# A change to a kernel

A Trainium2 kernel in raw Bass. Each change is traced through the code before it is run; then its result is given, and at the end why.

## The inputs

The reference program's inputs, by name, type and shape:

~~~text
L0_attn_x: float32 [4, 1024, 128]
L0_attn_in_proj_w: float32 [512, 128]
L0_attn_A_log: float32 [256, 16]
L0_attn_B_mat: float32 [256, 16]
L0_attn_C_mat: float32 [256, 16]
L0_attn_out_proj_w: float32 [128, 256]
L0_attn_ln_w: float32 [128]
L0_attn_ln_b: float32 [128]
L0_ffn_gate_w: float32 [128, 8]
L0_ffn_gate_b: float32 [8]
L0_ffn_w1: float32 [8, 128, 256]
L0_ffn_b1: float32 [8, 256]
L0_ffn_w2: float32 [8, 256, 128]
L0_ffn_b2: float32 [8, 128]
L1_attn_Wq: float32 [8, 128, 128]
L1_attn_Wk: float32 [8, 128, 128]
L1_attn_Wv: float32 [8, 128, 128]
L1_ffn_router_w: float32 [64, 128]
L1_ffn_correction_bias: float32 [64]
L1_ffn_up_w: float32 [64, 128, 64]
L1_ffn_down_w: float32 [64, 64, 128]
L1_ffn_shared_up_w: float32 [128, 256]
L1_ffn_shared_down_w: float32 [256, 128]
L2_attn_in_proj_w: float32 [512, 128]
L2_attn_conv_w: float32 [256, 1, 4]
L2_attn_conv_b: float32 [256]
L2_attn_x_proj_w: float32 [33, 256]
L2_attn_A_log: float32 [16]
L2_attn_D: float32 [256]
L2_attn_out_proj_w: float32 [128, 256]
L2_ffn_router_w: float32 [8, 128]
L2_ffn_W1: float32 [8, 128, 512]
L2_ffn_b1: float32 [8, 512]
L2_ffn_W2: float32 [8, 512, 128]
L2_ffn_b2: float32 [8, 128]
L3_attn_W_qkvb: float32 [3088, 128]
L3_attn_W_o: float32 [128, 1024]
L3_attn_ln_g: float32 [128]
L3_attn_ln_b: float32 [128]
L3_ffn_gate_w: float32 [128, 8]
L3_ffn_experts: float32 [8, 128, 128]
~~~

## The kernel

This version passes the check below. Parts that the changes do not touch are left out, as marked.

~~~python
import concourse.bass as bass
from concourse import mybir
from contextlib import ExitStack
F32 = mybir.dt.float32
BF16 = mybir.dt.bfloat16
U32 = mybir.dt.uint32
ALU = mybir.AluOpType
ACT = mybir.ActivationFunctionType
AX = mybir.AxisListType
P = 128
BATCH, SEQ, C = 4, 1024, 128
T = BATCH * SEQ
NT = T // P
# ... lines 14 to 19 left out
class Chain:
    def __init__(self, eng, sem, base=0):
        self.eng, self.sem, self.base, self.n = eng, sem, base, 0
    def link(self, ins):
        self.n += 1
        ins.then_inc(self.sem, 1)
        self.eng.wait_ge(self.sem, self.base + self.n)
def bcast(ap, n):
    return ap.unsqueeze(len(ap.shape)).to_broadcast(list(ap.shape) + [n])
class Stage:
    def __init__(self, nc, name):
        self.nc, self.name, self.ctx, self.sems = nc, name, ExitStack(), []
    def __enter__(self):
        return self
    def __exit__(self, *a):
        self.ctx.close()
        self.nc.clear_and_free_semaphores(self.sems)
        self.nc.all_engine_barrier()
    def sb(self, name, shape, dt=F32):
        return self.ctx.enter_context(self.nc.sbuf_tensor(f"{self.name}_{name}", shape, dt))
    def ps(self, name, shape=(P, 512), dt=F32):
        return self.ctx.enter_context(self.nc.psum_tensor(f"{self.name}_{name}", list(shape), dt))
    def sem(self, name):
        self.sems.append(self.nc.alloc_semaphore(f"{self.name}_{name}"))
        return self.sems[-1]
class Norm:
    def __init__(self, nc, s, X, XN, XT, ident, banks):
        self.nc, self.X, self.XN, self.XT, self.ident, self.banks = nc, X, XN, XT, ident, banks
# ... lines 48 to 100 left out
def mixer_and_top2(nc, X, XN, XT, ident, x_dram, in_proj_w, A_log, B_mat, C_mat, out_proj_w, ln_w, ln_b, gate_w, gate_b, w1, b1, w2, b2):
    DI, DS = B_mat.shape
# ... lines 103 to 107 left out
    HT = H // P
    NH = E * HT
# ... lines 110 to 114 left out
    LAST_TURN, NORM_IN, PROJECT, MIXED, GATES, STD, TURN_IN, LOGITS, EXP, REACH, SPREAD_W = 1, 2, 4, 9, 10, 13, 15, 18, 21, 20, 27
# ... lines 116 to 130 left out
    with Stage(nc, "mix") as s:
# ... lines 132 to 143 left out
        S, G = (s.sb(n, [P, NSEG, SEQ]) for n in ("S", "G"))
# ... lines 145 to 164 left out
        lg, ex, rank, tmp = (s.sb(n, [P, TPB, E]) for n in ("lg", "ex", "rank", "tmp"))
# ... lines 166 to 171 left out
        pj, po, ph = ([s.ps(f"{n}{k}") for k in range(2)] for n in ("pj", "po", "ph"))
        acc, tr = s.ps("acc"), s.ps("tr")
        w_in, c_in, w_mm, w_copied, exp_ready, pj_mm, pj_used, scanned, y_ready = (s.sem(n) for n in (
            "w_in", "c_in", "w_mm", "w_copied", "exp_ready", "pj_mm", "pj_used", "scanned", "y_ready"))
        reach_ready, most_ready, out_mm, x_added, ch, fix, apart = (s.sem(n) for n in (
# ... lines 177 to 187 left out
        with nc.Block() as block:
# ... lines 189 to 220 left out
            def _(pe):
# ... lines 222 to 318 left out
                for k in range(CT):
                    last = nc.tensor.transpose(pj[1][:, k * P:(k + 1) * P], wo[:, k * P:(k + 1) * P], ident[:])
# ... lines 321 to 488 left out
            def _(dve):
                c = Chain(dve, ch)
                tt, ts, stt, redu = nc.vector.tensor_tensor, nc.vector.tensor_scalar, nc.vector.scalar_tensor_tensor, nc.vector.tensor_reduce
                def correct(b, k, d):
# ... lines 493 to 496 left out
                    L = limS[:].rearrange("p k d -> p (k d)")[:, bass.ds(n, 1)]
# ... lines 498 to 511 left out
                def reaches(b):
                    dve.sem_inc(scanned, 1)
                    c.link(redu(mx[:], S[:], AX.X, ALU.max, apply_absolute_value=True))
                    for dr in range(2):
                        last = tt(reach[:, dr * CT:(dr + 1) * CT], absB[:], mx[:, dr * CT:(dr + 1) * CT].to_broadcast([P, CT, DS]), ALU.mult)
# ... lines 517 to 621 left out
                for d in range(DS):
                    last = nc.vector.memset(bit[:, :, d:d + 1], float(1 << d))
# ... lines 624 to 654 left out
def relu_attention(nc, X, XN, XT, ident, Wq, Wk, Wv):
# ... lines 656 to 662 left out
    with Stage(nc, "attn") as s:
# ... lines 664 to 686 left out
        with nc.Block() as block:
            @block.sync
            def _(sp):
                for dst, src in ((wq, Wq), (wk, Wk), (wv, Wv)):
                    sp.dma_start(dst[:], src.rearrange("h e d -> e h d")).then_inc(w_in, 16)
# ... lines 692 to 709 left out
            def _(pe):
                pe.wait_ge(w_in, 48)
                for h in range(H):
                    nc.tensor.matmul(sc[h // 4][:, (h % 4) * C:(h % 4 + 1) * C], wq[:, h], wk[:, h], start=True, stop=True)
                    last = nc.tensor.transpose(sc[2 + h // 4][:, (h % 4) * C:(h % 4 + 1) * C], wv[:, h], ident[:])
# ... lines 715 to 820 left out
def moe_grouped(nc, X, XN, XT, ident, router_w, bias, up_w, down_w, shared_up, shared_down):
    E, I = router_w.shape[0], up_w.shape[2]
    G, TOPG, K = 8, 4, 8
# ... lines 824 to 836 left out
    with Stage(nc, "grp") as s:
# ... lines 838 to 846 left out
        m1, m2, cnt, rank, tmp = (s.sb(n, [P, TPG, G]) for n in ("m1", "m2", "cnt", "rank", "tmp"))
# ... lines 848 to 855 left out
        ph, lx, po, tr = ([s.ps(f"{n}{k}") for k in range(2)] for n in ("ph", "lx", "po", "tr"))
# ... lines 857 to 859 left out
        up_mm, relu_done, sq_done, h_done, down_mm, o_copied, tr_mm, x_added, ch = (s.sem(n) for n in (
# ... lines 861 to 864 left out
        with nc.Block() as block:
# ... lines 866 to 889 left out
            def _(pool):
                nc.gpsimd.memset(reset[:], 1.0).then_inc(made, 1)
                pool.wait_ge(made, 1)
                nc.gpsimd.memset(reset[:, :, 0:1], 0.0).then_inc(made, 1)
# ... lines 894 to 998 left out
            def _(dve):
# ... lines 1000 to 1003 left out
                def flat(a):
                    return a[:].rearrange("p t g -> p (t g)")
# ... lines 1006 to 1093 left out
def selective_scan(nc, X, XN, XT, ident, in_proj_w, conv_w, conv_b, x_proj_w, A_log, D, out_proj_w):
    DI, TAPS = conv_w.shape[0], conv_w.shape[2]
    CT = DI // P
    N = A_log.shape[0]
    PAD = TAPS - 1
    L = 64
# ... lines 1100 to 1103 left out
    ROW = 1 + 2 * N
    with Stage(nc, "ssm") as s:
# ... lines 1106 to 1118 left out
        after = s.sb("after", [P, P])
# ... lines 1120 to 1150 left out
        G = s.sb("G", [P, 2, GROUP])
# ... lines 1152 to 1156 left out
        acc = s.ps("acc")
# ... lines 1158 to 1167 left out
        E_ready, EB_ready, bc_mm, G_ready, sum_mm, Mt_ready, y_mm, y_ready, out_mm, x_added, ch, ach = (s.sem(n) for n in (
# ... lines 1169 to 1173 left out
        with nc.Block() as block:
            @block.sync
            def _(sp):
                sp.dma_start(wi[:], in_proj_w.rearrange("(k p) c -> p k c", p=P)).then_inc(w_in, 16)
                sp.dma_start(wx[:], x_proj_w).then_inc(w_in, 16)
                sp.dma_start(wo[:], out_proj_w).then_inc(w_in, 16)
                sp.dma_start(cw[:], conv_w.rearrange("(k p) a t -> p k (a t)", p=P)).then_inc(c_in, 16)
                sp.dma_start(cbias[:], conv_b.rearrange("(k p) -> p k", p=P)).then_inc(c_in, 16)
                sp.dma_start(Ds[:], D.rearrange("(k p) -> p k", p=P)).then_inc(c_in, 16)
                sp.dma_start(negA[:], A_log.rearrange("(a n) -> a n", a=1).to_broadcast([P, N])).then_inc(c_in, 16)
                for k in range(P // N):
                    sp.dma_start(negArow[k * N:(k + 1) * N], A_log.rearrange("(n a) -> n a", a=1)).then_inc(c_in, 16)
            @block.gpsimd
            def _(pool):
# ... lines 1188 to 1211 left out
                for part in range(3):
                    pool.wait_ge(made, 19 + 4 * part)
                    for h in range(HALF):
                        base = -(h * 4 * N + part * N)
                        nc.gpsimd.affine_select(out=selC[:, :, h * L:(h + 1) * L], in_=selC[:, :, h * L:(h + 1) * L], compare_op=ALU.not_equal, fill=1.0,
                                                base=base, pattern=[[-1, N], [0, L]], channel_multiplier=1).then_inc(made, 1)
                        nc.gpsimd.affine_select(out=selR[:, h], in_=selR[:, h], compare_op=ALU.not_equal, fill=1.0,
                                                base=base, pattern=[[0, P // N], [-1, N]], channel_multiplier=1).then_inc(made, 1)
# ... lines 1220 to 1242 left out
            def _(pe):
# ... lines 1244 to 1246 left out
                for k in range(CT):
                    nc.tensor.transpose(pj[1][:, k * P:(k + 1) * P], wo[:, k * P:(k + 1) * P], ident[:])
                    last = nc.tensor.transpose(sm[:, k * P:k * P + ROW], wx[:, k * P:(k + 1) * P], ident[0:ROW, 0:ROW])
# ... lines 1250 to 1255 left out
                def project(b):
                    for n in range(8):
# ... lines 1258 to 1263 left out
                        at = b * SEQ + half * GROUP
# ... lines 1265 to 1468 left out
            def _(dve):
# ... lines 1470 to 1546 left out
                def mask(b):
# ... lines 1548 to 1550 left out
                    tt(Mt[:].rearrange("p i (h t) -> p i h t", h=HALF), acc[:].rearrange("p (i t) -> p i t", t=L).unsqueeze(2).to_broadcast([P, TPB, HALF, L]),
                       le[:].rearrange("p (h t) -> p h t", h=HALF).unsqueeze(1).to_broadcast([P, TPB, HALF, L]), ALU.mult).then_inc(Mt_ready, 1)
                def back(b):
                    par = b % 2
                    for k in range(CT):
                        for g in range(2):
                            m = b * 4 + k * 2 + g
                            at = slice(g * GROUP, (g + 1) * GROUP)
                            dve.wait_ge(y_mm, m + 1)
                            stt(yt[:, k, at], xc[:, par, k, at], Ds[:, k:k + 1], tp[g][:], ALU.mult, ALU.add).then_inc(yt_half, 1)
# ... lines 1561 to 1563 left out
                    for half in range(2):
                        t0 = b * TPB + half * TPG
                        tt(X[:, t0:t0 + TPG], pj[half][:].rearrange("p (t c) -> p t c", c=C), X[:, t0:t0 + TPG], ALU.add).then_inc(x_added, 1)
# ... lines 1567 to 1578 left out
def capacity_route(nc, X, XN, XT, ident, router_w, idx, rows, capacity, prefetch):
    E = router_w.shape[0]
    with Stage(nc, "route") as s:
        rw = s.sb("rw", [E, C])
        rwT = s.sb("rwT", [P, E])
        lg, ex, rank, tmp, hot = (s.sb(n, [P, NT, E]) for n in ("lg", "ex", "rank", "tmp", "hot"))
        hot16 = s.sb("hot16", [P, NT, E], BF16)
        red, prob, keep = (s.sb(n, [P, NT, 1]) for n in ("red", "prob", "keep"))
        pb = s.sb("pb", [P, T])
        before = s.sb("before", [P, P])
# ... lines 1589 to 1607 left out
        ahead_ready, cnt_mm, cnt_ready, cntT_mm, ch = (s.sem(n) for n in (
# ... lines 1609 to 1611 left out
        with nc.Block() as block:
            @block.sync
            def _(sp):
                sp.dma_start(rw[:], router_w).then_inc(rw_in, 16)
                prefetch(sp)
            @block.gpsimd
            def _(pool):
                nc.gpsimd.memset(steep[:], 100.0).then_inc(steep_made, 1)
                nc.gpsimd.memset(before[:], LEAST).then_inc(made, 1)
                nc.gpsimd.iota(number[:], pattern=[[P, NT]], base=(E - 1) * capacity, channel_multiplier=1).then_inc(made, 1)
                for e in range(E):
                    nc.gpsimd.memset(first[:, e:e + 1], float((e - 1) * capacity)).then_inc(made, 1)
                pool.wait_ge(made, 2 + E)
                nc.gpsimd.affine_select(out=before[:], in_=before[:], compare_op=ALU.is_gt, fill=0.0, base=0,
                                        pattern=[[1, P]], channel_multiplier=-1).then_inc(made, 1)
            @block.tensor
            def _(pe):
# ... lines 1629 to 1642 left out
                for i in range(NT):
# ... lines 1644 to 1646 left out
                    nc.tensor.transpose(bank[2 + g % 2][:, k * P:(k + 1) * P], prob[:, i].to_broadcast([P, P]), ident[:]).then_inc(pb_mm, 1)
# ... lines 1648 to 1663 left out
            def _(act):
# ... lines 1665 to 1674 left out
                for g in range(NG):
                    act.wait_ge(pb_mm, TPG * (g + 1))
                    nc.scalar.activation(pb[:, g * GROUP:(g + 1) * GROUP], bank[2 + g % 2][:], ACT.Copy).then_inc(pb_ready, 1)
                act.wait_ge(steep_made, 1)
                act.wait_ge(pb_ready, NG)
                for n, i in enumerate(ON_ACT):
# ... lines 1681 to 1684 left out
                    nc.scalar.activation(sign[:], pb[:], ACT.Sign, bias=prob[:, i], scale=-1.0).then_inc(sign_ready, 1)
# ... lines 1686 to 1696 left out
            def _(dve):
# ... lines 1698 to 1703 left out
                tt(lg[:], lg[:], red[:].to_broadcast([P, NT, E]), ALU.subtract).then_inc(shifted, 1)
                dve.wait_ge(exp_ready, 1)
                c.link(redu(red[:], ex[:], AX.X, ALU.add))
                nc.vector.reciprocal(prob[:], red[:]).then_inc(prob_ready, 1)
# ... lines 1708 to 1715 left out
                for i in range(NT):
                    a, b, p_i, to = i * P, (i + 1) * P, prob[:, i], ahead_of(i)
                    if i in ON_ACT:
                        wait_free(dve, i, ON_ACT)
                        stt(to[:, a:b], pb[:, a:b], p_i, before[:], ALU.subtract, ALU.is_lt).then_inc(diag_ready, 1)
# ... lines 1721 to 1726 left out
                    stt(to[:, a:b], pb[:, a:b], p_i, before[:], ALU.subtract, ALU.is_lt).then_inc(ahead_ready, 1)
# ... lines 1728 to 1741 left out
def moe_capacity(nc, X, XN, XT, ident, router_w, W1, b1, W2, b2):
    E, F = W1.shape[0], W1.shape[2]
    KT = F // P
    CAP = -(-T * 5 // (E * 4))
    TPE = CAP // P
    ROWS = (E - 1) * CAP
# ... lines 1748 to 1750 left out
    UNITS = [(0, g * TPG, TPG) for g in range(NG)]
# ... lines 1752 to 1754 left out
    with Stage(nc, "cap") as s:
# ... lines 1756 to 1764 left out
        def prefetch(sp):
            sp.dma_start(w1[:], W1.rearrange("e c f -> c e f")).then_inc(w_in, 16)
# ... lines 1767 to 1770 left out
            sp.dma_start(xs_dram[0:ROWS].rearrange("(a p) c -> p a c", p=P), zero[:]).then_inc(cleared, 16)
        with nc.Block() as block:
            @block.gpsimd
            def _(pool):
                nc.gpsimd.memset(zero[:], 0.0).then_inc(zeroed, 1)
                nc.gpsimd.iota(unused[:], pattern=[[P, (E - 1) * TPE]], base=T, channel_multiplier=1).then_inc(zeroed, 1)
                pool.wait_ge(zeroed, 2)
                nc.gpsimd.tensor_copy(zero[:, :, C], unused[:]).then_inc(zeroed, 1)
        capacity_route(nc, X, XN, XT, ident, router_w, idx, rows, CAP, prefetch)
        with Stage(nc, "experts") as s1:
# ... lines 1781 to 1794 left out
            def wait_stored(eng, U):
                if U < ND:
                    eng.wait_ge(stored[U % 4], 16 * (U // 4 + 1))
                else:
                    eng.wait_ge(put[U % 4], 16 * sum(n for V, (e, a, n) in enumerate(UNITS[:U + 1]) if V >= ND and V % 4 == U % 4))
            with nc.Block() as block:
                @block.gpsimd
                def _(pool):
                    pool.wait_ge(cleared, 16)
                    for i in range(NT):
                        nc.gpsimd.indirect_dma_start(xs_dram, bass.IndirectOffsetOnAxis(ap=idx[:, i:i + 1], axis=0), rows[:, i], None).then_inc(sent, 16)
                    pool.wait_ge(sent, 16 * NT)
                    for U in range(ND - 4, ND):
                        wait_stored(pool, U)
                    for U in range(ND, NU):
                        e, a, n = UNITS[U]
                        pool.wait_ge(place_ready, e)
                        pool.wait_ge(yo_ready, U + 1)
                        for t in range(n):
                            nc.gpsimd.indirect_dma_start(y_dram, bass.IndirectOffsetOnAxis(ap=place[:, e - 1, a + t:a + t + 1], axis=0),
                                                         yo[:, U % 4, t], None).then_inc(put[U % 4], 16)
                @block.sync
                def _(sp):
# ... lines 1818 to 1822 left out
                    def store(U):
                        e, a, n = UNITS[U]
                        r0 = a * P
                        sp.wait_ge(yo_ready, U + 1)
                        sp.dma_start(y_dram[r0:r0 + n * P].rearrange("(a p) c -> p a c", p=P), yo[:, U % 4, 0:n]).then_inc(stored[U % 4], 16)
# ... lines 1828 to 1837 left out
                    for g in range(NG):
                        r0 = g * GROUP
                        sp.dma_start(XN[:, g * TPG:(g + 1) * TPG], y_dram[r0:r0 + GROUP].rearrange("(a p) c -> p a c", p=P)).then_inc(back_in[g], 16)
# ... lines 1841 to 1892 left out
                def _(act):
                    act.wait_ge(w_in, 64)
                    for U, (e, a, n) in enumerate(UNITS):
                        for k in range(KT):
                            act.wait_ge(up_mm, U * KT + k + 1)
                            if k == 0 and U >= 2:
                                act.wait_ge(dn_mm, U - 1)
                            nc.scalar.activation(h[:, U % 2, k, 0:n * P], up[k % 2][:, 0:n * P], ACT.Relu,
                                                 bias=b1s[:, e * KT + k:e * KT + k + 1]).then_inc(relu_done, 1)
                        act.wait_ge(dn_mm, U + 1)
                        if U >= 2:
                            act.wait_ge(bk_mm, U - 1)
                        nc.scalar.activation(yT[:, U % 2, 0:n * P], dn[U % 2][:, 0:n * P], ACT.Identity, bias=b2s[:, e:e + 1]).then_inc(yT_ready, 1)
# ... lines 1906 to 1934 left out
def delta_rule(nc, X, XN, XT, ident, W_qkvb, W_o, ln_g, ln_b, gate_w, gates):
    S = BATCH
    D_ = 64
    NH = W_o.shape[1] // D_
    F = 2 * D_
    XP = D_ + 2
    JT = SEQ // P
    HQ = 4
    HD = NH * D_
    EPS = 1e-5
    SCALE = 1.0 / D_ ** 0.5
    UNIT_ROW = (0, 8, 13, 7)
    GROUPS, where = [], {}
    for s_ in range(S):
# ... lines 1949 to 1955 left out
    NORM = 16
    ROWS = NORM + 2 * S
    with Stage(nc, "delta") as s:
        wE = s.sb("wE", [P, 2, NH, XP])
        wv = s.sb("wv", [P, HD])
        wbT = s.sb("wbT", [P, NH])
        dots = s.sb("dots", [P, ROWS, JT, NH])
        h_dram = nc.dram_tensor("delta_h", [P, NT, C], F32).ap()
        h_out, h_in = s.sem("h_out"), s.sem("h_in")
        woT = s.sb("woT", [P, HD // P, C])
        with Stage(nc, "wload") as s1:
# ... lines 1967 to 1976 left out
            with nc.Block() as block:
                @block.sync
                def _(sp):
                    for part in range(3):
                        for h2 in range(2):
                            src = rows[:, part * D_:(part + 1) * D_, :].rearrange("(a g) o m -> g o a m", g=2)[h2]
                            sp.dma_start(wn[h2 * D_:(h2 + 1) * D_, part], src).then_inc(w_in, 16)
                    sp.dma_start(wbn[:], rows[:, 3 * D_, :]).then_inc(w_in, 16)
                    sp.dma_start(wo_n[:], W_o).then_inc(w_in, 16)
                    sp.dma_start(offset[:], ln_b.rearrange("(a c) -> a c", a=1).to_broadcast([P, C])).then_inc(offset_in, 16)
                    sp.wait_ge(norm.xn_ready, NT)
                    sp.dma_start(h_dram, XN[:]).then_inc(h_out, 16)
                @block.tensor
                def _(pe):
                    pe.wait_ge(w_in, 128)
                    for part in range(3):
                        for a in range(NCH):
                            last = nc.tensor.transpose(pw[part * 2 + a // 4][:, (a % 4) * P:(a % 4 + 1) * P], wn[:, part, a], ident[:])
                    nc.tensor.transpose(pw[6][:, 0:NH], wbn[:], ident[0:NH, 0:NH]).then_inc(w_mm, 1)
                    for a in range(NCH):
                        if a == 4:
                            pe.wait_ge(w_copied, 7)
                        last = nc.tensor.transpose(pw[7 if a < 4 else 0][:, (a % 4) * P:(a % 4 + 1) * P], wo_n[:, a * P:(a + 1) * P], ident[:])
                        if a % 4 == 3:
                            last.then_inc(w_mm, 1)
                    for g in range(NG):
                        norm.turn(pe, g)
                @block.scalar
                def _(act):
# ... lines 2006 to 2016 left out
                    nc.scalar.activation(wbT[:], pw[6][:, 0:NH], ACT.Copy).then_inc(w_copied, 1)
# ... lines 2018 to 2024 left out
                def _(dve):
                    norm.vector(dve)
                @block.gpsimd
                def _(pool):
                    pool.wait_ge(offset_in, 16)
                    for g in range(NG):
                        pool.wait_ge(norm.xn_ready, (g + 1) * TPG)
                        x = X[:, g * TPG:(g + 1) * TPG]
                        nc.gpsimd.tensor_tensor(x, x, offset[:].unsqueeze(1).to_broadcast([P, TPG, C]), ALU.add).then_inc(x_moved, 1)
                    pool.wait_ge(x_moved, NG)
        XTj = XT[:].rearrange("p (t j n) -> p t j n", t=S, j=JT)
        with Stage(nc, "dots") as s1:
# ... lines 2037 to 2043 left out
            UNITS = [(hq, rows) for hq in range(2) for rows in (FOLDED, SUMMED)]
            NU = len(UNITS)
            PB = 3
            ON_VECTOR = (3, 2)
# ... lines 2048 to 2059 left out
            def product(I, u, p):
                hq, rows = UNITS[u]
                s_, r0, i0, n = rows[p]
                hs = slice(hq * HQ, (hq + 1) * HQ)
                a0 = 2 * s_ + 1 + i0
                key = g[:, I % 2, 2 * s_:2 * s_ + 1, hs].to_broadcast([P, n, HQ, F])
# ... lines 2066 to 2075 left out
            with nc.Block() as block:
                @block.gpsimd
                def _(pool):
                    pool.wait_ge(h_out, 16)
                    for I in range(NI):
                        for u, p in PARTS:
                            s_, r0, i0, n = UNITS[u][1][p]
                            pool.wait_ge(g_ready, NF * I + 2 * s_ + 1 + i0 + n)
                            if p == 0:
                                wait_slot(pool, I, u)
                            dst, a, key = product(I, u, p)
                            nc.gpsimd.tensor_tensor(dst, a, key, ALU.mult).then_inc(pp_ready, 1)
# ... lines 2088 to 2122 left out
                def _(act):
# ... lines 2124 to 2131 left out
                    def clip(I, u, p):
                        wait_product(act, I, u, p)
                        s_, r0, i0, n = UNITS[u][1][p]
                        v_ = slot[(I * NU + u) % SLOTS][:, r0 + i0:r0 + i0 + n].rearrange("p n h f -> p (n h f)")
                        nc.scalar.activation(v_, v_, ACT.Relu).then_inc(relu_done, 1)
                    def sums(I, u, p):
# ... lines 2138 to 2142 left out
                        s_, r0, i0, n = rows[p]
                        for r in range(r0 + i0, r0 + i0 + n):
                            for h in range(HQ):
                                h0 = hh * HH + hq * HQ + h
                                v_ = slot[(I * NU + u) % SLOTS][:, r, h]
                                ins = nc.scalar.activation(v_, v_, ACT.Relu, accum_out=dots[:, 8 + r, j, h0:h0 + 1])
                        if p == 2:
                            ins.then_inc(summed, 1)
                    def keep_key(I):
                        hq, rows = UNITS[ON_VECTOR[0]]
                        s_ = rows[ON_VECTOR[1]][0]
                        act.wait_ge(g_ready, NF * I + 2 * s_ + 1)
                        if I:
                            act.wait_ge(vp_ready, I)
                        nc.scalar.activation(key_p[:].rearrange("p (h f) -> p h f", h=HQ), g[:, I % 2, 2 * s_, hq * HQ:(hq + 1) * HQ], ACT.Copy).then_inc(key_ready, 1)
# ... lines 2158 to 2184 left out
                def _(dve):
# ... lines 2186 to 2203 left out
                    def norms(I):
# ... lines 2205 to 2208 left out
                        redu(dots[:, NORM:NORM + NF, j, hh * HH:(hh + 1) * HH], g[:, I % 2], AX.X, ALU.add, apply_absolute_value=True).then_inc(n_ready, 1)
                    def collect(I, u):
# ... lines 2211 to 2216 left out
                        redu(dots[:, 0:8, j, h0:h0 + HQ], fold[:].rearrange("p (n h f) -> p n h f", h=HQ, f=FW),
# ... lines 2218 to 2221 left out
                    for I in range(NI):
# ... lines 2223 to 2229 left out
                        dst, a, key = product(I, *ON_VECTOR)
                        dve.wait_ge(key_ready, I + 1)
                        tt(dst, a, key_p[:].rearrange("p (a h f) -> p a h f", a=1, h=HQ).to_broadcast(list(a.shape)), ALU.mult).then_inc(vp_ready, 1)
                        norms(I + 1)
                    collect(NI - 1, 2)
# ... lines 2235 to 2330 stand in the diff
            lT = s1.sb("lT", [P, 2, HD // P, P])
            pv = [s1.ps(f"pv{k}") for k in range(2)]
            pt = [[s1.ps(f"pt{k}{h}") for h in range(2)] for k in range(2)]
            po, tr = s1.ps("po"), s1.ps("tr")
# ... lines 2335 to 2341 left out
            logits = po[:, GROUP - NT * E:].rearrange("p (i e) -> p i e", e=E)
            gw_in, logits_mm = s1.sem("gw_in"), s1.sem("logits_mm")
            affine_in, consts, diag_ready, ach, turned, xnT_ready, y_mm, y_taken, xt_ready, fch = (s1.sem(n) for n in (
                "affine_in", "consts", "diag_ready", "act_chain", "turned", "xnT_ready", "y_mm", "y_taken", "xt_ready", "factor_chain"))
# ... lines 2346 to 2352 stand in the diff
            v_mm, v_ready, acc_first, part_ready, added, acc_ready, t_mm, lT_ready, out_mm, x_done = (s1.sem(n) for n in (
                "v_mm", "v_ready", "acc_first", "part_ready", "added", "acc_ready", "t_mm", "lT_ready", "out_mm", "x_done"))
            NPART = S * (S - 1) // 2
            with nc.Block() as block:
                @block.tensor
                def _(pe):
# ... lines 2359 to 2366 left out
                    def sums(j, t):
# ... lines 2368 to 2371 left out
                        for a in range(HD // P):
                            ins = nc.tensor.transpose(pt[t % 2][a // 4][:, (a % 4) * P:(a % 4 + 1) * P],
                                                      acc[:, n % 2].rearrange("p h d -> p (h d)")[:, a * P:(a + 1) * P], ident[:])
                        ins.then_inc(t_mm, 1)
                    def gate(n):
                        j = due(n, GATES)
# ... lines 2378 to 2382 left out
                    def project(n):
# ... lines 2384 to 2394 left out
                        for a in range(HD // P):
                            nc.tensor.matmul(po[:, 0:C], lT[:, n % 2, a], woT[:, a], start=(a == 0), stop=False)
                        nc.tensor.matmul(po[:, 0:C], ident[:], XN[:, t * JT + j], start=False, stop=True).then_inc(out_mm, 1)
# ... lines 2398 to 2401 left out
                    def late(n):
                        j = due(n, TURN_2)
# ... lines 2404 to 2407 left out
                        j = due(n, TURN)
# ... lines 2409 to 2412 left out
                        j = due(n, GAIN)
                        if j is not None:
                            pe.wait_ge(xnT_ready, j + 1)
                            for t in range(S):
                                y = tr[:, t * P:(t + 1) * P]
# ... lines 2418 to 2423 stand in the diff
                    pe.wait_ge(diag_ready, 1)
                    pe.wait_ge(gw_in, 16)
                    for j in range(JT):
                        for t in range(S):
# ... lines 2428 to 2435 left out
                def _(act):
# ... lines 2437 to 2444 left out
                    def finish(n):
# ... lines 2446 to 2449 left out
                        nc.scalar.activation(XN[:, t * JT + j], po[:, 0:C], ACT.Copy, accum_out=total[:, 0, t:t + 1]).then_inc(x_done, 1)
                    def statistics(j, second, src):
                        c.link(nc.scalar.activation(negm[:, second], total[:, second], ACT.Copy, scale=-1.0 / C))
                        for t in range(S):
                            ins = nc.scalar.activation(square[:, t], src[:, t * JT + j], ACT.Square, bias=negm[:, second, t:t + 1],
                                                       accum_out=spread[:, second, t:t + 1])
                        c.link(ins)
                        nc.scalar.activation(dev[:, second], spread[:, second], ACT.Sqrt, bias=eps[:], scale=1.0 / C).then_inc(std_ready[second], 1)
                    def normalise(j, second, src):
                        act.wait_ge(factors_ready[second], j + 1)
                        for t in range(S):
                            ins = nc.scalar.activation(XN[:, t * JT + j], src[:, t * JT + j], ACT.Identity,
                                                       bias=move[:, second, t:t + 1], scale=rstd[:, second, t:t + 1])
                        ins.then_inc(normed[second], 1)
                    def late(n):
                        j = due(n, NORM_2)
                        if j is not None:
                            normalise(j, 1, X)
                        j = due(n, TURN_2)
                        if j is not None:
                            act.wait_ge(turned, 2 * j + 2)
                            nc.scalar.activation(XTj[:, :, j], tr[:].rearrange("p (t n) -> p t n", t=S), ACT.Copy).then_inc(xt_ready, 1)
                        j = due(n, STATS)
# ... lines 2473 to 2479 stand in the diff
                        if j is not None:
                            act.wait_ge(turned, 2 * j + 1)
                            nc.scalar.activation(xnT[:], tr[:], ACT.Copy).then_inc(xnT_ready, 1)
                        j = due(n, GAIN)
                        if j is not None:
                            act.wait_ge(y_mm, j + 1)
                            for t in range(S):
                                ins = nc.scalar.activation(X[:, t * JT + j], tr[:, t * P:(t + 1) * P], ACT.Copy, accum_out=total[:, 1, t:t + 1])
                            ins.then_inc(y_taken, 1)
# ... lines 2489 to 2494 stand in the diff
                    for j in range(JT):
                        for t in range(S):
                            n = j * S + t
                            act.wait_ge(t_mm, n + 1)
# ... lines 2499 to 2505 left out
                            late(n)
                    for n in range(NN, LAST + S):
                        finish(n - 1)
                        late(n)
# ... lines 2510 to 2515 stand in the diff
                def _(pool):
                    nc.gpsimd.memset(eps[:], LN_EPS).then_inc(consts, 1)
                @block.vector
# ... lines 2519 to 2530 stand in the diff
                    for j in range(JT):
                        for t in range(S):
                            n = j * S + t
# ... lines 2534 to 2536 left out
                            ins = tt(acc[:, n % 2], v[:, j % 2, 0], bcast(alpha[:, t, 0, j], D_), ALU.mult)
# ... lines 2538 to 2540 left out
                            for r in range(1, t + 1):
                                tt(part[:, r - 1], v[:, j % 2, r], bcast(alpha[:, t, r, j], D_), ALU.mult).then_inc(part_ready, 1)
                            for r in range(1, t + 1):
# ... lines 2544 to 2549 left out
                                ins = tt(acc[:, n % 2], acc[:, n % 2], part[:, r - 1], ALU.add)
# ... lines 2551 to 2556 left out
def sinkhorn_places(nc, ident, v, chosen, place, order_b, number, experts, w, w_in):
# ... lines 2558 to 2561 left out
    ROWS = BATCH * E
    EIGHT = 8
    with Stage(nc, "sink") as s:
# ... lines 2565 to 2570 left out
        left = s.sb("left", [ROWS, 2, SEQ])
        best = s.sb("best", [ROWS, TAKEN])
        spot = s.sb("spot", [ROWS, TAKEN], U32)
        spot_f = s.sb("spot_f", [ROWS, TAKEN])
        vt = [s.ps(f"vt{h}") for h in range(2)]
        sums_, ct = s.ps("sums"), s.ps("chosenT")
        made, own_ready, sums_mm, vt_mm, left_ready, spot_ready, chosen_mm = (s.sem(n) for n in (
            "made", "own_ready", "sums_mm", "vt_mm", "left_ready", "spot_ready", "chosen_mm"))
        best_ready, vp_ready, chosen_ready, ch = (s.sem(n) for n in ("best_ready", "vp_ready", "chosen_ready", "vector_chain"))
        with nc.Block() as block:
            @block.sync
            def _(sp):
                sp.dma_start(w[:], experts.rearrange("e c f -> c e f")).then_inc(w_in, 16)
            @block.gpsimd
            def _(pool):
                nc.gpsimd.memset(ones[:], 1.0).then_inc(made, 1)
                for e in range(E):
                    nc.gpsimd.memset(number[:, e:e + 1], e + 1.0).then_inc(made, 1)
            @block.tensor
            def _(pe):
                pe.wait_ge(made, 1)
                for it in range(ITERS):
                    pe.wait_ge(own_ready, it + 1)
                    nc.tensor.matmul(sums_[:, 0:ROWS], ones[:], own_sum[:].rearrange("p b e -> p (b e)"), start=True, stop=True).then_inc(sums_mm, 1)
                pe.wait_ge(vp_ready, 1)
                for t in range(TPB):
                    ins = nc.tensor.transpose(vt[t // TPG][0:ROWS, (t % TPG) * P:(t % TPG + 1) * P], vp[:, t].rearrange("p b e -> p (b e)"), ident[:])
                    if t % TPG == TPG - 1:
                        ins.then_inc(vt_mm, 1)
                pe.wait_ge(spot_ready, 1)
                nc.tensor.transpose(ct[:, 0:ROWS], spot_f[:], ident[0:ROWS, 0:ROWS]).then_inc(chosen_mm, 1)
            @block.scalar
            def _(act):
                for h in range(2):
                    act.wait_ge(vt_mm, h + 1)
                    nc.scalar.activation(left[:, 0, h * GROUP:(h + 1) * GROUP], vt[h][0:ROWS, :], ACT.Copy).then_inc(left_ready, 1)
            @block.vector
            def _(dve):
                c = Chain(dve, ch)
                tt, ts, redu = nc.vector.tensor_tensor, nc.vector.tensor_scalar, nc.vector.tensor_reduce
                v4 = v[:].rearrange("p (b t) e -> p b t e", b=BATCH)
                for it in range(ITERS):
                    redu(own_sum[:], v[:].rearrange("p (b t) e -> p b e t", b=BATCH), AX.X, ALU.add).then_inc(own_ready, 1)
                    dve.wait_ge(sums_mm, it + 1)
                    c.link(nc.vector.reciprocal(col[:], sums_[:, 0:ROWS].rearrange("p (b e) -> p b e", e=E)))
                    c.link(tt(v4, v4, col[:].unsqueeze(2).to_broadcast([P, BATCH, TPB, E]), ALU.mult))
                    c.link(redu(row[:], v[:], AX.X, ALU.add))
                    c.link(nc.vector.reciprocal(row[:], row[:]))
# ... lines 2619 to 2621 left out
                c.link(nc.vector.tensor_tensor_scan(place[:], ones[:, 0:1].to_broadcast([P, SEQ]), ones[:, 0:1].to_broadcast([P, SEQ]),
# ... lines 2623 to 2638 left out
                nc.vector.tensor_copy(chosen[:], ct[:, 0:ROWS]).then_inc(chosen_ready, 1)
                dve.wait_ge(chosen_ready, 1)
def sinkhorn_experts(nc, X, XN, XT, ident, out_dram, v, experts):
    E = experts.shape[0]
    EPB = GROUP // C
    SETS = 3
    TPB = SEQ // P
    ROWS = BATCH * E
# ... lines 2647 to 2649 left out
    with Stage(nc, "exp") as s:
        w = s.sb("w", [P, E, C])
        w_in = s.sem("w_in")
        chosen = s.sb("chosen", [P, ROWS])
# ... lines 2654 to 2660 left out
        key, taken = (s.sb(n, [P, NT, E]) for n in ("key", "taken"))
        rowm = s.sb("rowm", [P, NT, 1])
        rk = s.ps("rank")
        po = [[s.ps(f"po{k}{h}") for h in range(E // EPB)] for k in range(SETS)]
        out_mm, vec_added, part_ready, pool_added, ch, fold, x_out, hit_ready, rank_mm, coef_ready = (s.sem(n) for n in (
            "out_mm", "vec_added", "part_ready", "pool_added", "vector_chain", "fold", "x_out", "hit_ready", "rank_mm", "coef_ready"))
        with nc.Block() as block:
            @block.sync
            def _(sp):
                for g in range(NG):
                    sp.wait_ge(vec_added, (g + 1) * TPG // 2)
                    sp.wait_ge(pool_added, (g + 1) * TPG // 2)
                    sp.dma_start(out_dram[:, g * TPG:(g + 1) * TPG], X[:, g * TPG:(g + 1) * TPG]).then_inc(x_out, 16)
                sp.wait_ge(x_out, 16 * NG)
# ... lines 2675 to 2707 left out
            def _(act):
                for k in range(NT // 2):
                    i = 2 * k + 1
                    act.wait_ge(coef_ready, i // TPB + 1)
                    act.wait_ge(out_mm, i + 1)
                    if k >= 2:
                        act.wait_ge(pool_added, k - 1)
                    for e in range(E):
                        ins = nc.scalar.activation(part[:, k % 2, e * C:(e + 1) * C], po[i % SETS][e // EPB][:, (e % EPB) * C:(e % EPB + 1) * C],
                                                   ACT.Identity, scale=coef[:, i, e:e + 1])
                    ins.then_inc(part_ready, 1)
            @block.gpsimd
            def _(pool):
                c = Chain(pool, fold)
                for k in range(NT // 2):
                    i = 2 * k + 1
                    pool.wait_ge(part_ready, k + 1)
                    w_ = E * C // 2
                    while w_ >= C:
                        c.link(nc.gpsimd.tensor_tensor(part[:, k % 2, 0:w_], part[:, k % 2, 0:w_], part[:, k % 2, w_:2 * w_], ALU.add))
                        w_ //= 2
                    nc.gpsimd.tensor_tensor(X[:, i], X[:, i], part[:, k % 2, 0:C], ALU.add).then_inc(pool_added, 1)
            @block.vector
            def _(dve):
# ... lines 2732 to 2738 left out
                def coefficients(b):
# ... lines 2740 to 2748 left out
                    tt(coef[:, own], key[:, own], v[:, own], ALU.mult).then_inc(coef_ready, 1)
# ... lines 2750 to 2772 left out
        XN = s.sb("xn", [P, NT, C])
        XT = s.sb("xt", [P, T])
# ... lines 2775 to 2781 left out
            def _(pool):
                nc.gpsimd.memset(ident[:], 0.0).then_inc(made, 1)
                pool.wait_ge(made, 1)
                nc.gpsimd.affine_select(out=ident[:], in_=ident[:], compare_op=ALU.not_equal, fill=1.0, base=0,
                                        pattern=[[-1, P]], channel_multiplier=1).then_inc(made, 1)
                pool.wait_ge(made, 2)
# ... lines 2788 to 2817 left out
~~~

## The check

Each version is built for the chip and then run in the instruction-level simulator with its race detector on. The run must end, and the outputs must be finite and agree with the reference within bounds. A version can fail by a data race, a semaphore race, a deadlock, NaN or inf, wrong values, a read of memory that it has not written, or a refusal by the build. The simulator fills memory that was never written with NaN and refuses most reads of bytes that still belong to an earlier tile.

## Change 1, to the kernel above

~~~diff
--- before.py
+++ after.py
@@ -2235,96 +2235,12 @@
                     dve.wait_ge(d_ready, 2 * NI)
                     dve.wait_ge(n_ready, NI)
         alpha = s.sb("alpha", [P, S, S, JT, NH])
-        with Stage(nc, "alg") as s1:
+        with Stage(nc, "out") as s1:
             W1 = JT * NH
-            beta = s1.sb("beta", [P, S, W1])
-            kd = s1.sb("kd", [P, S, W1])
-            den = s1.sb("den", [P, S, W1])
+            beta, kd, den = (s1.sb(n, [P, S, W1]) for n in ("beta", "kd", "den"))
             m = s1.sb("m", [P, S, S, W1])
-            tmp = s1.sb("tmp", [P, W1])
-            acc = s1.sb("acc", [P, W1])
-            pb = s1.ps("pb")
-            b_mm, b_ready, ch = s1.sem("b_mm"), s1.sem("b_ready"), s1.sem("vector_chain")
-            with nc.Block() as block:
-                @block.sync
-                def _(sp):
-                    sp.dma_start(XN[:], h_dram).then_inc(h_in, 16)
-                @block.tensor
-                def _(pe):
-                    for i in range(NT):
-                        last = nc.tensor.matmul(pb[:, i * NH:(i + 1) * NH], XT[:, i * P:(i + 1) * P], wbT[:], start=True, stop=True)
-                    last.then_inc(b_mm, 1)
-                @block.scalar
-                def _(act):
-                    act.wait_ge(b_mm, 1)
-                    nc.scalar.activation(beta[:].rearrange("p t w -> p (t w)"), pb[:], ACT.Sigmoid).then_inc(b_ready, 1)
-                @block.vector
-                def _(dve):
-                    c = Chain(dve, ch)
-                    tt, ts = nc.vector.tensor_tensor, nc.vector.tensor_scalar
-                    dve.wait_ge(b_ready, 1)
-                    c.link(nc.vector.memset(alpha[:], 0.0))
-                    def d(*key):
-                        return dots[:, where[key]].rearrange("p j h -> p (j h)")
-                    def mul(out, a, b):
-                        c.link(tt(out, a, b, ALU.mult))
-                    def add(out, a, b):
-                        c.link(tt(out, a, b, ALU.add))
-                    rows_ = dots[:, NORM:ROWS].rearrange("p t j h -> p (t j h)")
-                    c.link(nc.vector.reciprocal(rows_, rows_))
-                    def flat(rows_):
-                        return rows_.rearrange("p t j h -> p t (j h)")
-                    def scale_groups(of_queries, of_keys, keys):
-                        for step in range(2):
-                            for t0, n, s_, isq, r0 in GROUPS:
-                                rows_ = flat(dots[:, r0:r0 + 2 * n - 1:2])
-                                by = (of_queries if isq else of_keys)[:, t0:t0 + n] if step == 0 else keys[:, s_:s_ + 1].to_broadcast([P, n, W1])
-                                ins = tt(rows_, rows_, by, ALU.mult)
-                                ins.then_inc(ch, 1)
-                            c.n += len(GROUPS)
-                            dve.wait_ge(ch, c.base + c.n)
-                    nk = flat(dots[:, NORM:ROWS:2])
-                    nq = flat(dots[:, NORM + 1:ROWS:2])
-                    scale_groups(nq, nk, nk)
-                    c.link(nc.vector.memset(kd[:, 0], 1.0))
-                    for t in range(1, S):
-                        if t == 1:
-                            c.link(nc.vector.tensor_copy(kd[:, 1], d("k", 1, 0)))
-                        else:
-                            add(kd[:, t], d("k", t, 0), d("k", t, 1))
-                            if t == 3:
-                                add(kd[:, t], kd[:, t], d("k", t, 2))
-                    for t in range(S):
-                        if t == 0:
-                            c.link(nc.vector.tensor_copy(den[:, 0], d("q", 0, 0)))
-                        else:
-                            add(den[:, t], d("q", t, 0), d("q", t, 1))
-                            for s_ in range(2, t + 1):
-                                add(den[:, t], den[:, t], d("q", t, s_))
-                    mul(beta[:], beta[:], kd[:])
-                    c.link(ts(kd[:], kd[:], EPS, None, ALU.add))
-                    c.link(nc.vector.reciprocal(kd[:], kd[:]))
-                    c.link(ts(den[:], den[:], EPS, None, ALU.add))
-                    c.link(nc.vector.reciprocal(den[:], den[:]))
-                    c.link(ts(den[:], den[:], SCALE, None, ALU.mult))
-                    scale_groups(den, kd, kd)
-                    for t in range(S):
-                        c.link(nc.vector.tensor_copy(m[:, t, t], beta[:, t]))
-                        for r in range(t):
-                            mul(acc[:], d("k", t, r), m[:, r, r])
-                            for s_ in range(r + 1, t):
-                                mul(tmp[:], d("k", t, s_), m[:, s_, r])
-                                add(acc[:], acc[:], tmp[:])
-                            mul(acc[:], acc[:], beta[:, t])
-                            c.link(ts(m[:, t, r], acc[:], -1.0, None, ALU.mult))
-                    for t in range(S):
-                        for r in range(t + 1):
-                            a = alpha[:, t, r].rearrange("p j h -> p (j h)")
-                            mul(a, d("q", t, r), m[:, r, r])
-                            for s_ in range(r + 1, t + 1):
-                                mul(tmp[:], d("q", t, s_), m[:, s_, r])
-                                add(a, a, tmp[:])
-        with Stage(nc, "out") as s1:
+            tmp, low = s1.sb("tmp", [P, W1]), s1.sb("low", [P, W1])
+            b_mm, b_ready, ch = s1.sem("b_mm"), s1.sem("b_ready"), s1.sem("algebra_chain")
             v = s1.sb("v", [P, 2, S, NH, D_])
             acc = s1.sb("acc", [P, 2, NH, D_])
             part = s1.sb("part", [P, S - 1, NH, D_])
@@ -2346,7 +2262,7 @@
             std_ready, factors_ready, normed = ([s1.sem(f"{n}{k}") for k in range(2)] for n in ("std_ready", "factors_ready", "normed"))
             NN = JT * S
             LAST = NN + 9
-            STATS, NORM, TURN, GAIN, NORM_2, TURN_2, GATES = 4, 7, 8, 9, 11, 12, 13
+            STATS, NORM_1, TURN, GAIN, NORM_2, TURN_2, GATES = 4, 7, 8, 9, 11, 12, 13
             def due(n, at):
                 j, k = divmod(n - at, S)
                 return j if k == 0 and 0 <= j < JT else None
@@ -2418,6 +2334,9 @@
                                 nc.tensor.matmul(y, xnT[:, t * P:(t + 1) * P], diag[:], start=True, stop=False)
                                 ins = nc.tensor.matmul(y, ident[:], X[:, t * JT + j], start=False, stop=True)
                             ins.then_inc(y_mm, 1)
+                    for i in range(NT):
+                        last = nc.tensor.matmul(po[:, i * NH:(i + 1) * NH], XT[:, i * P:(i + 1) * P], wbT[:], start=True, stop=True)
+                    last.then_inc(b_mm, 1)
                     for t in range(S):
                         values(0, t)
                     pe.wait_ge(h_in, 16)
@@ -2473,7 +2392,7 @@
                         if j is not None:
                             act.wait_ge(x_done, S * (j + 1))
                             statistics(j, 0, XN)
-                        j = due(n, NORM)
+                        j = due(n, NORM_1)
                         if j is not None:
                             normalise(j, 0, XN)
                         j = due(n, TURN)
@@ -2489,6 +2408,8 @@
                             act.wait_ge(y_taken, j + 1)
                             statistics(j, 1, X)
                     c = Chain(act, ach)
+                    act.wait_ge(b_mm, 1)
+                    nc.scalar.activation(beta[:].rearrange("p t w -> p (t w)"), po[:], ACT.Sigmoid).then_inc(b_ready, 1)
                     act.wait_ge(consts, 1)
                     for t in range(S):
                         take(0, t)
@@ -2510,6 +2431,7 @@
                     act.wait_ge(xt_ready, JT)
                 @block.sync
                 def _(sp):
+                    sp.dma_start(XN[:], h_dram).then_inc(h_in, 16)
                     sp.dma_start(gain[:], ln_g.rearrange("(c a) -> c a", a=1)).then_inc(affine_in, 16)
                     sp.dma_start(gw[:], gate_w).then_inc(gw_in, 16)
                 @block.gpsimd
@@ -2519,12 +2441,77 @@
                 def _(dve):
                     tt = nc.vector.tensor_tensor
                     def factors(n):
-                        for second, at in enumerate((NORM, NORM_2)):
+                        for second, at in enumerate((NORM_1, NORM_2)):
                             j = due(n, at)
                             if j is not None:
                                 dve.wait_ge(std_ready[second], j + 1)
                                 c.link(nc.vector.reciprocal(rstd[:, second], dev[:, second]))
                                 tt(move[:, second], negm[:, second], rstd[:, second], ALU.mult).then_inc(factors_ready[second], 1)
+                    def algebra():
+                        c = Chain(dve, ch)
+                        ts = nc.vector.tensor_scalar
+                        def d(*key):
+                            return dots[:, where[key]].rearrange("p j h -> p (j h)")
+                        def mul(out, a, b):
+                            c.link(tt(out, a, b, ALU.mult))
+                        def add(out, a, b):
+                            c.link(tt(out, a, b, ALU.add))
+                        rows_ = dots[:, NORM:ROWS].rearrange("p t j h -> p (t j h)")
+                        c.link(nc.vector.reciprocal(rows_, rows_))
+                        def flat(rows_):
+                            return rows_.rearrange("p t j h -> p t (j h)")
+                        def scale_groups(of_queries, of_keys, keys):
+                            for step in range(2):
+                                for t0, n, s_, isq, r0 in GROUPS:
+                                    rows_ = flat(dots[:, r0:r0 + 2 * n - 1:2])
+                                    by = (of_queries if isq else of_keys)[:, t0:t0 + n] if step == 0 else keys[:, s_:s_ + 1].to_broadcast([P, n, W1])
+                                    ins = tt(rows_, rows_, by, ALU.mult)
+                                    ins.then_inc(ch, 1)
+                                c.n += len(GROUPS)
+                                dve.wait_ge(ch, c.base + c.n)
+                        nk = flat(dots[:, NORM:ROWS:2])
+                        nq = flat(dots[:, NORM + 1:ROWS:2])
+                        scale_groups(nq, nk, nk)
+                        c.link(nc.vector.memset(kd[:, 0], 1.0))
+                        for t in range(1, S):
+                            if t == 1:
+                                c.link(nc.vector.tensor_copy(kd[:, 1], d("k", 1, 0)))
+                            else:
+                                add(kd[:, t], d("k", t, 0), d("k", t, 1))
+                                if t == 3:
+                                    add(kd[:, t], kd[:, t], d("k", t, 2))
+                        for t in range(S):
+                            if t == 0:
+                                c.link(nc.vector.tensor_copy(den[:, 0], d("q", 0, 0)))
+                            else:
+                                add(den[:, t], d("q", t, 0), d("q", t, 1))
+                                for s_ in range(2, t + 1):
+                                    add(den[:, t], den[:, t], d("q", t, s_))
+                        dve.wait_ge(b_ready, 1)
+                        mul(beta[:], beta[:], kd[:])
+                        c.link(ts(kd[:], kd[:], EPS, None, ALU.add))
+                        c.link(nc.vector.reciprocal(kd[:], kd[:]))
+                        c.link(ts(den[:], den[:], EPS, None, ALU.add))
+                        c.link(nc.vector.reciprocal(den[:], den[:]))
+                        c.link(ts(den[:], den[:], SCALE, None, ALU.mult))
+                        scale_groups(den, kd, kd)
+                        for t in range(S):
+                            c.link(nc.vector.tensor_copy(m[:, t, t], beta[:, t]))
+                            for r in range(t):
+                                mul(low[:], d("k", t, r), m[:, r, r])
+                                for s_ in range(r + 1, t):
+                                    mul(tmp[:], d("k", t, s_), m[:, s_, r])
+                                    add(low[:], low[:], tmp[:])
+                                mul(low[:], low[:], beta[:, t])
+                                c.link(ts(m[:, t, r], low[:], -1.0, None, ALU.mult))
+                        for t in range(S):
+                            for r in range(t + 1):
+                                a = alpha[:, t, r].rearrange("p j h -> p (j h)")
+                                mul(a, d("q", t, r), m[:, r, r])
+                                for s_ in range(r + 1, t + 1):
+                                    mul(tmp[:], d("q", t, s_), m[:, s_, r])
+                                    add(a, a, tmp[:])
+                    algebra()
                     c = Chain(dve, fch)
                     dve.wait_ge(affine_in, 16)
                     nc.vector.tensor_scalar(diag[:], ident[:], gain[:], None, ALU.mult).then_inc(diag_ready, 1)
~~~

### Trace

1. The hunks, in order.
   - Allocations: stage "alg" disappears and its buffers `beta, kd, den, m, tmp` move into stage "out". Its `acc` becomes `low`, its bank `pb` is dropped, and `b_mm, b_ready, ch` become semaphores of "out". The `memset(alpha[:], 0.0)` goes, as does the early `wait_ge(b_ready, 1)`.
   - Constants: local `NORM` (7) becomes `NORM_1`.
   - PE: NT matmuls into `po` with `b_mm`, ahead of `values(0, t)`.
   - ACT: `due(n, NORM)` becomes `due(n, NORM_1)`, and a Sigmoid of `po` into `beta` is added ahead of the `consts` wait.
   - SP: the load of `XN` from `h_dram` goes first in the "out" block.
   - DVE: `NORM_1` in `factors`; `algebra()` runs before the `diag` write.

2. Shapes. `pt` holds HD//P transposes at four per bank over two banks, and `logits` sits at the tail of `po`. JT = 1024/128 = 8, NT = 32, S = 4. The Sigmoid writes `beta`, S*W1 = 4*8*NH = 32*NH columns, from all 512 columns of `po`, so NH is 16. The matmuls write columns i*16 to i*16+16, the last being 496 to 512, so every column read has been written. Column i*NH + h with i = t*JT + j matches `p (t w)` with w = (j h).

3. PSUM count. `pv` takes 2 banks, `pt` 4, `po` 1 and `tr` 1, which makes 8. No bank is added because `pb` is replaced by `po`. Each matmul has start=True and stop=True; by the Trainium skill's PSUM page that clears bits over the bank, not data, and no group stays open across them. The 32 products stand.

4. SBUF growth. `beta`, `kd` and `den` are 4*128*4 = 2 KiB each, `m` is 8 KiB, and `tmp` and `low` are 0.5 KiB each: 15 KiB in all. The visible large residents are X, XN, XT at 48 KiB, `wE` about 8.25, `wv` 4, `dots` 24*8*16*4 = 12, `woT` 4, `alpha` 8, `v` 32, `acc` 8, `part` 12 and `lT` 8. With the growth that is near 159 KiB, against about 208 usable. The "out" buffers of the left-out lines cannot be totalled, but the visible names `xnT`, `square` and `diag` are of small tile size. A refusal for space is unlikely.

5. Does any later PE write to `po` overtake the Sigmoid's read? Writers are `po[:, 0:C]` in `project` and the logits at GATES = 13 or later. The first waits of `project` are left out, but its operand `lT` follows the `t_mm` transposes, which read `acc`. DVE writes `acc` from `alpha`, and `alpha` is computed after `dve.wait_ge(b_ready, 1)`. ACT also reaches its `act.wait_ge(t_mm, n + 1)` only after the Sigmoid in its FIFO. `b_ready` is attached to the Sigmoid, so the chain Sigmoid, DVE algebra, `acc`, PE transpose, `project` orders the overwrite. The logits come later on PE. Meanwhile `values(0, t)` has `pv` as its banks, so ACT reading `po` does not meet PE there.

6. Does dropping the zeroing of `alpha` leave NaN to be read? Writes in `algebra`: for t = 0, r = 0; t = 1, r = 0, 1; t = 3, r = 0 to 3. Reads: `alpha[:, t, 0, j]` and `alpha[:, t, r, j]` with `for r in range(1, t + 1)`. For t = 0 only r = 0 is read; for t = 3, r = 0 to 3. The triangle r > t is not read in the printed lines. Within a write, `mul(a, ...)` stores before `add(a, a, tmp[:])`, and `c.link` waits on each.

7. Is `m` written before it is read? For t = 0, `m[:, 0, 0]` is copied. For t = 1, r = 0 reads `m[:, 0, 0]` and writes `m[:, 1, 0]`. For t = 3, r = 1 reads `m[1][1]` and `m[2][1]`, both from earlier t. In the output loop s_ runs r+1 to t, all below or on the diagonal. `kd[:, 0]` is memset and 1 to 3 are filled; `den` 0 to 3 are filled before the EPS add. `beta` is first touched by DVE after `wait_ge(b_ready, 1)`; everything before it uses `dots`, `kd` and `den` only. The moved wait still covers its only consumer.

8. Which `NORM` does `algebra` see? It slices `dots[:, NORM:ROWS]` at call time. A value of 7 would have sliced rows 7 to 24. With the rename, `NORM = 16` of the function's head remains, ROWS = 24, and the slice covers 8 norm rows: `nk` takes 16, 18, 20, 22 and `nq` 17, 19, 21, 23. Printed users of the schedule constant, `late` on ACT and `factors`, use `NORM_1`. Whether a left-out line still names the old constant cannot be seen; PE's printed `late` uses TURN_2, TURN and GAIN.

9. Are the other Python names intact? `acc` in "out" is the [P, 2, NH, D_] tile and `algebra` uses `low`, so no clash arises. `c` inside `algebra` is local with semaphore `ch`; the outer `c = Chain(dve, fch)` is bound before any printed call of `factors`. `tt` is defined above `algebra`, and `ts` within it. Semaphore `ch` starts at 0 with base 0. In `scale_groups`, each of the len(GROUPS) instructions adds 1, `c.n` grows by the same number, and the wait asks for the total. Only DVE increments it, and no wait can be met by a foreign increment.

10. Are the DVE pairs without a wait safe? Inside `scale_groups` the groups of one step have no wait between them, but each works on its own `r0` rows; the two steps are separated by the wait. The norm rows used as multipliers are at 16 and above and were completed by the linked reciprocal. The GROUPS definition is partly left out, yet the routine itself is moved without alteration. The last `alpha` write is linked, so later reads follow completion.

11. Is `XN` safe with its load now in the same block? SP increments `h_in` by 16 once; PE has `pe.wait_ge(h_in, 16)` ahead of `project`. ACT first writes `XN` in `finish`, in a routine that drains `po` after the matmul that reads XN, and `statistics` waits `x_done`. `algebra` and the beta matmuls do not touch XN. `h_dram` is complete: pool waited `h_out` in "dots", ahead of the stage barrier. `h_in` belongs to the outer stage and outlives the block.

12. Is `XT` rewritten under the beta matmuls? ACT writes `XTj` only after `turned`, which rises from PE instructions issued after those matmuls; the Trainium skill's TensorE page states that MATMULs complete in program order. `wbT` was made in an earlier stage.

13. Can the start deadlock? PE reaches `b_mm` with no new wait. ACT waits `b_mm`, which needs PE only. Then `consts` comes from pool. DVE waits `b_ready`, then `affine_in` from SP. PE at `values(0, t)` may need `v_ready` from ACT, which is past the Sigmoid by then. `diag_ready` follows `algebra`, whose only foreign wait is `b_ready`. No cycle appears.

14. Weighing. No printed line gives a fault. The riskiest new access is the reuse of `po`, closed by `dve.wait_ge(b_ready, 1)` ahead of everything that leads to `project`. The second is the shared name `NORM`, closed by `NORM_1`. The third is the missing zero fill, closed by `for r in range(1, t + 1)`. Residual doubt is for name or size clashes in left-out lines. The forecast is a pass.

Verdict before the run: it passes the check (chance of passing: 88 in 100).

### Result

The version passed the check.

## Why change 1 passed

A near version produced NaN or inf:

~~~text
NonfiniteError: delta_dots has 1 nonfinite elements, 0.002034505208333333%
~~~

From that version to this one:

~~~diff
--- before.py
+++ after.py
@@ -2263,5 +2263,5 @@
             NN = JT * S
             LAST = NN + 9
-            STATS, NORM, TURN, GAIN, NORM_2, TURN_2, GATES = 4, 7, 8, 9, 11, 12, 13
+            STATS, NORM_1, TURN, GAIN, NORM_2, TURN_2, GATES = 4, 7, 8, 9, 11, 12, 13
             def due(n, at):
                 j, k = divmod(n - at, S)
@@ -2393,5 +2393,5 @@
                             act.wait_ge(x_done, S * (j + 1))
                             statistics(j, 0, XN)
-                        j = due(n, NORM)
+                        j = due(n, NORM_1)
                         if j is not None:
                             normalise(j, 0, XN)
@@ -2442,5 +2442,5 @@
                     tt = nc.vector.tensor_tensor
                     def factors(n):
-                        for second, at in enumerate((NORM, NORM_2)):
+                        for second, at in enumerate((NORM_1, NORM_2)):
                             j = due(n, at)
                             if j is not None:
~~~

The easiest place to break was the name `NORM`. `delta_rule` sets `NORM = 16` for the norm rows of `dots`. In the old "alg" stage the algebra ran before the "out" stage set its schedule constants, so binding `NORM` to 7 there came too late to hurt. Now `algebra()` runs after that line, and a nested Python function reads the enclosing variable when it is called. `STATS, NORM_1, TURN, GAIN, NORM_2, TURN_2, GATES = 4, 7, 8, 9, 11, 12, 13` leaves `NORM` at 16, so `dots[:, NORM:ROWS]`, `nk` and `nq` cover rows 16 to 23.

The near version differs only in that name. With 7 the slice is 17 rows, 7 to 23: `reciprocal` inverts rows 7 to 15 too, and `nk`, `nq` start at rows 7 and 8. Its message names `delta_dots`. One element at 0.0020345% means 49152 elements, which is 128 partitions times 3 rows times 128 columns. That fits a three-row product in `scale_groups`, while the reciprocal itself would have 278528. The instruction is only likely, as `GROUPS` is partly left out.

The deciding rule is Python's name lookup, in the code. The reuse of `po` is held by `dve.wait_ge(b_ready, 1)`.

On a chip. No chip run of this version is shown, and a pass in the simulator leaves that open.

The trace in hindsight. The forecast was right, and step 8 decided it: the rename keeps `NORM` at 16 for `algebra`, which the near version's failure confirms. Step 8 has one false count: "A value of 7 would have sliced rows 7 to 24"; `7:24` is rows 7 to 23, 17 rows. Step 14 ranked this name second, behind `po`.

Steps 5, 12 and 13 rest partly on left-out lines: the banks of `values`, the increments of `turned`, and the wait on `v_ready`. Step 10 leans on the partly hidden `GROUPS`. The pass settles the doubts over hidden names and buffer space and, in the simulator, the one over the first use of `po`.

To carry over. When code moves into a nested function that runs later in the same Python function, check each outer name it reads for a rebinding between the old place and the new call, here `NORM`.
